# A change to a kernel

A Trainium2 kernel in Tile. Each change is traced through the code before it is run; then its result is given, and at the end why.

## The inputs

From the reference program:

~~~python
kernel_name = 'mk_perceiver_d2_seqx_r4_8e91da'
~~~

The reference program's inputs, by name, type and shape:

~~~text
x: float32 [32, 64, 256]
ctx_1024: float32 [32, 1601, 256]
mask_BxS2_ik0: int32 [32, 1601]
L0_xattn_wq: float32 [256, 256]
L0_xattn_bq: float32 [256]
L0_xattn_wk: float32 [256, 256]
L0_xattn_bk: float32 [256]
L0_xattn_wv: float32 [256, 256]
L0_xattn_bv: float32 [256]
L0_xattn_wo: float32 [256, 256]
L0_xattn_bo: float32 [256]
L0_attn_basis_q: float32 [32, 256]
L0_attn_phase_q: float32 [256, 32]
L0_attn_amp_q: float32 [256, 32]
L0_attn_basis_k: float32 [32, 256]
L0_attn_phase_k: float32 [256, 32]
L0_attn_amp_k: float32 [256, 32]
L0_attn_basis_v: float32 [32, 256]
L0_attn_phase_v: float32 [256, 32]
L0_attn_amp_v: float32 [256, 32]
L0_attn_basis_o: float32 [32, 256]
L0_attn_phase_o: float32 [256, 32]
L0_attn_amp_o: float32 [256, 32]
L0_ffn_Wg: float32 [256, 1]
L0_ffn_Wq: float32 [256, 256]
L0_ffn_Wk: float32 [256, 256]
L0_ffn_Wv: float32 [256, 256]
L0_ffn_Wo: float32 [256, 256]
L1_xattn_q_w: float32 [256, 256]
L1_xattn_q_b: float32 [256]
L1_xattn_k_w: float32 [256, 256]
L1_xattn_k_b: float32 [256]
L1_xattn_v_w: float32 [256, 256]
L1_xattn_v_b: float32 [256]
L1_attn_ln_gamma: float32 [256]
L1_attn_ln_beta: float32 [256]
L1_attn_w_qkv: float32 [256, 3072]
L1_attn_w_out: float32 [1024, 256]
L1_attn_log_temp: float32 [1]
L1_ffn_Wq: float32 [256, 512]
L1_ffn_bq: float32 [512]
L1_ffn_bn_gamma: float32 [64]
L1_ffn_bn_beta: float32 [64]
L1_ffn_sub_key0: float32 [32, 32]
L1_ffn_sub_key1: float32 [32, 32]
L1_ffn_expert_down: float32 [256, 256]
L1_ffn_expert_up: float32 [256, 256]
~~~

## The kernel

This version passes the check below. Parts that the changes do not touch are left out, as marked.

~~~python
import math
from contextlib import ExitStack
import concourse.bass as bass
import concourse.tile as tile
from concourse import bass_isa, mybir
from concourse._compat import with_exitstack
from concourse.masks import make_identity
F32 = mybir.dt.float32
F32R = mybir.dt.float32r
BF16 = mybir.dt.bfloat16
I32 = mybir.dt.int32
AF = mybir.ActivationFunctionType
ALU = mybir.AluOpType
AX = mybir.AxisListType
PSUM = bass.MemoryType.PSUM
DRAM = bass.MemoryType.DRAM
P = 128
NB, NQ, D = 32, 64, 256
NT = NB * NQ // P
NTOK = NB * NQ
NG = NB // 4
NK = 1601
NCH = (NK + P - 1) // P
NKP = NCH * P
NKE = NK + 1
KEYGROUPS = [(0, 3), (3, 3), (6, 3), (9, 2), (11, 2)]
KG = 3 * P
NATGROUPS = [(0, 401), (401, 400), (801, 400), (1201, 400)]
PARTS = (0, 0, 0, 1, 1, 2)
QPARTS = (0, 1, 2, 0, 1, 0)
NH = 32
INNER = 1024
MAGIC = 12582912.0
NEG = -1.0e30
def drain(steps):
    while True:
        try:
            next(steps)
        except StopIteration as end:
            return end.value
class Kernel:
    def __init__(self, ctx, tc, ins, out):
# ... lines 43 to 45 left out
        self.const = ctx.enter_context(tc.tile_pool(name="const", bufs=1))
        self.X = self.const.tile([P, NT, D], F32, tag="X", name="X")
        self.ident = self.const.tile([P, P], F32, tag="ident", name="ident")
        make_identity(nc, self.ident)
        self.identb = self.const.tile([P, P], BF16, tag="identb", name="identb")
        nc.vector.tensor_copy(self.identb, self.ident)
        self.mhalf = self.const.tile([P, 64], F32, tag="mhalf", name="mhalf")
        nc.gpsimd.memset(self.mhalf, -0.5)
        self.sc = ctx.enter_context(tc.tile_pool(name="sa1_sc", bufs=1))
        keep = ctx.enter_context(tc.tile_pool(name="keep", bufs=1, space=DRAM))
        self.hd = keep.tile([P, NT, D], F32, tag="hd", name="hd")
        self.wid = keep.tile([2, P, 3 * INNER], BF16, tag="wid", name="wid")
        self.wod = keep.tile([P, 8, D], BF16, tag="wod", name="wod")
        self.mh = self.const.tile([P, NT], F32, tag="mh", name="mh")
    def evac(self, dst, src):
        self.flip ^= 1
        if self.flip:
            self.nc.scalar.copy(dst, src)
        else:
            self.nc.vector.tensor_copy(dst, src)
    def load_natural(self, dst, src):
        self.nc.sync.dma_start(dst, src.rearrange("(n p) m -> p n m", p=P))
    def load_cols(self, pool, src, n, name):
        t = pool.tile([P, n], F32, tag=name, name=name)
        with self.nc.allow_non_contiguous_dma(reason="a bias, once"):
            self.nc.sync.dma_start(t, src.rearrange("(n p) -> p n", p=P))
        return t
    def load_row(self, pool, src, n, name):
        t = pool.tile([P, n], F32, tag=name, name=name)
        self.nc.sync.dma_start(t, src.unsqueeze(0).to_broadcast([P, n]))
        return t
    def load_weight(self, pool, name):
        w = pool.tile([P, 2, D], F32, tag=name, name=name)
        self.load_natural(w, self.ins[name])
        return w
    def load_weight_T(self, pool, ps, name):
        raw = pool.tile([P, 2, D], F32, tag="wraw", name=f"raw_{name}", bufs=2)
        self.load_natural(raw, self.ins[name])
        w = pool.tile([P, 2, D], F32, tag=name, name=name)
        for ic in range(2):
            tp = ps.tile([P, 512], F32, tag="mm", name=f"tp_{name}_{ic}")
            for oc in range(2):
                self.nc.tensor.transpose(
                    tp[:, oc * P : (oc + 1) * P], raw[:, oc, ic * P : (ic + 1) * P], self.ident
                )
            self.evac(w[:, ic, :], tp[:, :D])
        return w
    def inv_sqrt(self, pool, var, eps, name):
        nc = self.nc
        shape = list(var.shape)
        v = pool.tile(shape, F32, tag="isq_v", name=f"{name}_v")
        y = pool.tile(shape, F32, tag="isq_y", name=f"{name}_y")
        t = pool.tile(shape, F32, tag="isq_t", name=f"{name}_t")
# ... lines 99 to 106 left out
    def norm_stats(self, pool, src, name):
        nc = self.nc
        st = pool.tile([P, NT, 6], F32, tag="ln_st", name=f"{name}_st")
        mv = pool.tile([P, NT, 2], F32, tag="ln_mv", name=f"{name}_mv")
        for t in range(NT):
            nc.vector.bn_stats(st[:, t, :], src[:, t, :])
            nc.vector.bn_aggr(mv[:, t, :], st[:, t, :])
        return mv, self.inv_sqrt(pool, mv[:, :, 1], 1e-5, name)
    def layernorm_T(self, pool, ps, dst, name):
        nc = self.nc
        mv, rstd = self.norm_stats(pool, self.X, name)
        for g in range(4):
            xn = pool.tile([P, 4, D], F32, tag="ln_xn", name=f"{name}_xn{g}", bufs=2)
# ... lines 120 to 125 left out
            for cc in range(2):
                tp = ps.tile([P, 512], F32, tag="mm", name=f"{name}_tp{g}_{cc}")
# ... lines 128 to 132 left out
    def project(self, ps, w, xT, col, n, name):
        t = ps.tile([P, 512], F32, tag="mm", name=name)
        for cc in range(2):
            self.nc.tensor.matmul(
                t[:, :n], w[:, cc, col : col + P], xT[:, cc, :], start=(cc == 0), stop=(cc == 1)
            )
        return t
    def power(self, pool, v, name):
        nc = self.nc
        shape = list(v.shape)
        y = pool.tile(shape, F32, tag="rq_y", name=f"{name}_y")
        t = pool.tile(shape, F32, tag="rq_t", name=f"{name}_t")
        nc.gpsimd.tensor_tensor(y, v, self.mhalf[:, : shape[1]], ALU.pow)
        nc.gpsimd.tensor_tensor(t, y, y, ALU.mult)
        nc.gpsimd.tensor_tensor(t, t, v, ALU.mult)
        nc.gpsimd.tensor_scalar(t, t, -0.5, 1.5, ALU.mult, ALU.add)
        nc.gpsimd.tensor_tensor(y, y, t, ALU.mult)
        return y
    def rsqrt(self, pool, var, eps, name):
        v = pool.tile(list(var.shape), F32, tag="rq_v", name=f"{name}_v")
        self.nc.gpsimd.tensor_scalar(v, var, eps, None, ALU.add)
        return self.power(pool, v, name)
    def split_fp32r(self, pool, src, name, tag):
        nc = self.nc
        hi = pool.tile(list(src.shape), F32R, tag=f"{tag}_hi", name=f"{name}_hi")
        lo = pool.tile(list(src.shape), F32R, tag=f"{tag}_lo", name=f"{name}_lo")
        nc.vector.tensor_copy(hi, src)
        nc.vector.tensor_tensor(lo, src, hi.bitcast(F32), ALU.subtract)
        return hi, lo
    def cosine(self, pool, dst, ph, name, tags):
# ... lines 163 to 167 left out
        n = pool.tile(shape, F32, tag=tags[0], name=f"{name}_n")
        r = pool.tile(shape, F32, tag=tags[1], name=f"{name}_r")
# ... lines 170 to 177 left out
    WNAMES = (
# ... lines 179 to 181 left out
    def load_x(self, t, n):
        xin = self.ins["x"].rearrange("b q d -> (b q) d").rearrange("(t p) d -> p t d", p=P)
        self.nc.sync.dma_start(self.X[:, t : t + n, :], xin[:, t : t + n, :])
    def biases(self, wp, n, which):
        b = self.WNAMES[n][3]
        got = []
        for x in which:
            full = self.ins[b % x if n else b + x]
            if x == "v":
                got.append(self.load_row(wp, full, D, f"b{x}{n}"))
            else:
                got.append(self.load_cols(wp, full, 2, f"b{x}{n}"))
        return got
    def stream_setup(self, wp, bg, bank):
# ... lines 196 to 201 left out
        self.wT = wp.tile([P, D], F32, tag="wT", name="wT")
        self.woT = wp.tile([NH, D], F32, tag="woT", name="woT")
        self.basT = wp.tile([P, 2, P], F32, tag="basT", name="basT")
        ph = bg.tile([P, 2, 4 * NH], F32, tag="kz", name="ph")
        am = bg.tile([P, 2, 4 * NH], F32, tag="pT", name="am")
        bas = bg.tile([P, D], F32, tag="kT", name="bas")
# ... lines 208 to 215 left out
        self.own = wp.tile([P, 8], F32, tag="own", name="own")
# ... lines 217 to 219 left out
        self.blk = wp.tile([P, P], F32, tag="blk", name="blk")
# ... lines 221 to 223 left out
        self.blkb = wp.tile([P, P], BF16, tag="blkb", name="blkb")
        nc.vector.tensor_copy(self.blkb, self.blk)
        yield
        self.eye = wp.tile([P, NQ], F32, tag="eye", name="eye")
        nc.vector.tensor_tensor(self.eye, self.ident[:, :64], self.ident[:, 64:], ALU.add)
        tri = bg.tile([P, P], F32, tag="oT", name="tri")
# ... lines 230 to 234 left out
        self.tri = wp.tile([P, NQ], F32, tag="tri", name="tri64")
# ... lines 236 to 238 left out
        self.v2 = wp.tile([P, 4, 8, 32], F32, tag="v2", name="v2")
        nc.gpsimd.memset(self.v2, 0.0)
        nc.gpsimd.memset(self.v2[:, :, :, 16:17], 1.0)
        w = bg.tile([P, 2, 4 * NH], F32, tag="e", name="w_holo")
# ... lines 243 to 260 left out
        for cc in range(2):
# ... lines 262 to 266 left out
        for c0 in (0, half):
            n = min(half, NK - c0)
            mi = bg.tile([NB, half], I32, tag="kz", name=f"mi{c0}")
# ... lines 270 to 272 left out
            mf = bg.tile([NB, half], BF16, tag="pT", name=f"mf{c0}")
# ... lines 274 to 276 left out
    def temperature(self):
        nc, sc = self.nc, self.sc
        lt = sc.tile([P, 1], F32, tag="lt", name="sa1_lt")
# ... lines 280 to 284 left out
        tr = sc.tile([P, 1], F32, tag="tr", name="sa1_tr")
        tg = sc.tile([P, 1], F32, tag="tg", name="sa1_tg")
# ... lines 287 to 295 left out
    def affine_grids(self, bg):
        nc = self.nc
        self.gb = []
        for i, x in enumerate(("gamma", "beta")):
# ... lines 300 to 305 left out
            m = self.sc.tile([P, 1], F32, tag="gb_m", name=f"sa1_{x}_m")
# ... lines 307 to 309 left out
            t = bg.tile([P, D], F32, tag="sp", name=f"sa1_{x}_t")
# ... lines 311 to 315 left out
    def weight_pieces(self, which):
        if which == "L1_attn_w_qkv":
            return [
                (self.ins[which][i * P : (i + 1) * P, c : c + 256], self.wid[i, :, c : c + 256])
                for i in range(2) for c in range(0, 3 * INNER, 256)
            ]
        return [
            (
                self.ins[which][i * P : (i + 1) * P, :], self.wod[:, i, :]
            )
            for i in range(8)
        ]
    def weight_max(self, bg, which, got):
        nc = self.nc
        for i, (src, _) in enumerate(self.weight_pieces(which)):
            shape = [P] + list(src.shape)[1:]
            w = bg.tile(shape, F32, tag="sp", name=f"{which}_a{i}")
# ... lines 333 to 340 left out
    def weight_grid(self, which, got):
        m = self.all_max(self.sc, got, f"{which}_am")
        yield
        yield
        self.wscale[which] = yield from self.grid_steps(self.sc, m, f"{which}_g")
        yield
    def weight_round(self, bg, which):
        nc = self.nc
        for i, (src, dst) in enumerate(self.weight_pieces(which)):
            shape = [P] + list(src.shape)[1:]
            w = bg.tile(shape, F32, tag="sp", name=f"{which}_b{i}")
# ... lines 352 to 354 left out
            r = bg.tile(shape, BF16, tag="spr", name=f"{which}_r{i}")
# ... lines 356 to 361 left out
    def twice_normed(self, small, bg, t):
        nc = self.nc
        h = bg.tile([P, D], F32, tag="sp", name=f"sa1_h{t}")
        for i, src in enumerate((self.X[:, t, :], h)):
            name = f"sa1_n{i}_{t}"
            st = small.tile([P, 2, 6], F32, tag="st", name=f"{name}_st")
            mv = small.tile([P, 2, 2], F32, tag="mv", name=f"{name}_mv")
# ... lines 369 to 383 left out
    def stream(self):
        nc, tc, ins = self.nc, self.tc, self.ins
        with ExitStack() as ctx:
            def pool(tag, bufs=1, **kw):
                return ctx.enter_context(tc.tile_pool(name=f"st_{tag}", bufs=bufs, **kw))
# ... lines 389 to 405 left out
            self.rows = dram.tile([NB, 3, NKP], BF16, tag="rows", name="rows")
            self.wscale = {}
            acc = ps_a.tile([P, 8, NQ], F32, tag="acc", name="acc")
            nc.vector.memset(acc, 0.0)
            def layer(b):
                return b // NB
            def nrows(b):
                return (96, 98) if layer(b) == 0 else (97, 99)
            banks = [0, 0]
            def bank(name):
                banks[0] += 1
                banks[1] ^= 1
                return ps_m.tile([P, 512], F32, tag=f"mm{banks[1]}", name=name)
            def normed(g, name):
                x = self.X[:, 2 * g : 2 * g + 2, :]
                st = small.tile([P, 2, 6], F32, tag="st", name=f"{name}_st{g}")
                mv = small.tile([P, 2, 2], F32, tag="mv", name=f"{name}_mv{g}")
                for t in range(2):
                    nc.vector.bn_stats(st[:, t, :], x[:, t, :])
                    nc.vector.bn_aggr(mv[:, t, :], st[:, t, :])
                rstd = self.rsqrt(small, mv[:, :, 1], 1e-5, f"{name}_rs{g}")
                yield
                yield
                xn = bg.tile([P, 2, D], F32, tag="xn", name=f"{name}_xn{g}")
                for t in range(2):
                    nc.vector.tensor_scalar(
                        xn[:, t, :], x[:, t, :], mv[:, t, 0:1], rstd[:, t : t + 1],
                        ALU.subtract, ALU.mult,
                    )
                yield
                tp = bank(f"{name}_xt{g}")
                for cc in range(2):
                    for t in range(2):
                        nc.tensor.transpose(
                            tp[:, (2 * cc + t) * P : (2 * cc + t + 1) * P],
                            xn[:, t, cc * P : (cc + 1) * P], self.ident,
                        )
                xT = bg.tile([P, 2, 2 * P], F32, tag="xT", name=f"{name}_xT{g}")
                nc.scalar.copy(xT, tp.rearrange("p (c n) -> p c n", c=2))
                yield
                return xT
            def project(dst, w, xT, name):
                t = bank(name).rearrange("p (c n) -> p c n", c=2)
                for oc in range(2):
                    for cc in range(2):
                        nc.tensor.matmul(
                            t[:, oc, :], w[:, cc, oc * P : (oc + 1) * P], xT[:, cc, :],
                            start=(cc == 0), stop=(cc == 1),
                        )
                return t
            qsts = {}
            def queries(n, g):
# ... lines 458 to 462 left out
                qf = bg.tile([P, 2, 2 * P], F32, tag="qf", name=f"{name}_qf{g}")
# ... lines 464 to 469 left out
                qs = bg.tile([P, 3, 2, 2 * P], BF16, tag="e", name=f"{name}_qs{g}")
# ... lines 471 to 476 left out
                qd = dq.tile([3, D, 2 * P], BF16, tag="qd", name=f"{name}_qd{g}")
# ... lines 478 to 480 left out
                q = kq.tile([P, 16, 2 * P], BF16, tag="qst", name=f"{name}_qst{g}")
# ... lines 482 to 492 left out
            def heads_out(raw, name, f=""):
# ... lines 494 to 499 left out
                rs = small.tile([P, 16], F32, tag="rs", name=f"{name}_rc")
                nc.vector.reciprocal(rs, tp[:, :, 16])
                o = bg.tile([P, 16, 16], F32, tag=f + "o", name=f"{name}_o")
# ... lines 503 to 507 left out
            def flipped(o, name, f=""):
                tp = bank(f"{name}_oT").rearrange("p (c n) -> p c n", n=P)
                for c in range(2):
                    nc.tensor.transpose(tp[:, c, :], o[:, c * P : (c + 1) * P], self.ident)
                oT = bg.tile([P, 2, P], F32, tag=f + "oT", name=f"{name}_oTs")
                nc.scalar.copy(oT, tp[:, :2, :])
                yield
                return oT
            def finish(n, t):
                name = f"xa{n}_{t}"
                raw = bg.tile([P, 8, NQ], F32, tag="fraw", name=f"{name}_raw")
# ... lines 519 to 537 left out
            def attention(g, name, qT, kT, mask, out):
                def own_keys(t, c):
                    kz = bg.tile([P, 2, 8, NQ], F32, tag="kz", name=f"{name}_kz{g}_{t}_{c}")
                    for b in range(2):
                        nc.gpsimd.tensor_tensor(
                            kz[:, b],
                            kT[:, c, (2 * t + b) * NQ : (2 * t + b + 1) * NQ]
                            .unsqueeze(1).to_broadcast([P, 8, NQ]),
                            self.own.unsqueeze(2).to_broadcast([P, 8, NQ]), ALU.mult,
                        )
                        yield
                    return kz
                for t in range(2):
                    e = bg.tile([P, 2, 8, NQ], F32, tag="e", name=f"{name}_e{g}_{t}")
                    kz = yield from own_keys(t, 0)
                    for c in range(2):
# ... lines 554 to 567 left out
                        mx = small.tile([P, 8], F32, tag="mx8", name=f"{name}_mx{g}_{t}_{c}")
# ... lines 569 to 577 left out
                    pT = bg.tile([P, 8, P], F32, tag="pT", name=f"{name}_pT{g}_{t}")
# ... lines 579 to 599 left out
                    raw = bg.tile([P, 8, NQ], F32, tag="kz", name=f"{name}_raw{g}_{t}")
# ... lines 601 to 620 left out
            def self0(g):
# ... lines 622 to 628 left out
                rT = bg.tile([3 * NH, 2 * P], F32, tag="oT", name=f"sa0_rT{g}")
# ... lines 630 to 637 left out
                qT = bg.tile([P, 2, 2 * P], F32, tag="qf", name=f"sa0_qT{g}")
# ... lines 639 to 646 left out
                kT = bg.tile([P, 2, 2 * P], F32, tag="kT", name=f"sa0_kT{g}")
# ... lines 648 to 651 left out
                def out(t, oT):
# ... lines 653 to 658 left out
                    ro = bg.tile([NH, P], F32, tag="ro", name=f"sa0_rs{g}_{t}")
# ... lines 660 to 667 left out
            def ffn0(g):
# ... lines 669 to 676 left out
                def two(tag):
                    return small.tile([P, 2], F32, tag=f"ff_{tag}", name=f"ff0_{tag}{g}")
                def wide(tag, dt=F32):
                    return bg.tile([P, 2, NQ], dt, tag=f"ff_{tag}", name=f"ff0_{tag}{g}")
# ... lines 681 to 726 left out
                qT = bg.tile([P, 2, 2 * P], F32, tag="qf", name=f"ff0_qT{g}")
# ... lines 728 to 730 left out
                kT = bg.tile([P, 2, 2 * P], F32, tag="kT", name=f"ff0_kT{g}")
# ... lines 732 to 736 left out
                def out(t, oT):
                    ao = bank(f"ff0_ao{g}_{t}")
                    for c in range(2):
                        nc.tensor.matmul(
                            ao[:, :D], oT[:, c, :], self.wff[3][:, c, :],
                            start=(c == 0), stop=(c == 1),
                        )
                    x = self.X[:, 2 * g + t, :]
                    nc.vector.scalar_tensor_tensor(
                        x, ao[:, :D], gsel[:, t : t + 1], x, ALU.mult, ALU.add
                    )
                    yield
                yield from attention(g, "ff0", qT, kT, mask, out)
            def load(b, g):
                c0, n = KEYGROUPS[g]
                raw = inp.tile([P, 2, KG], F32, tag="raw", name=f"raw{b}_{g}")
                nc.sync.dma_start(
                    raw[:, :, : n * P],
                    ins["ctx_1024"][b % NB, :, c0 * P : (c0 + n) * P].rearrange(
                        "(c p) n -> p c n", p=P
                    ),
                )
                return raw
            def split(b, g, raw):
                n = KEYGROUPS[g][1] * P
                hi = inp.tile([P, 2, KG], F32R, tag="chi", name=f"chi{b}_{g}")
                lo = inp.tile([P, 2, KG], F32R, tag="clo", name=f"clo{b}_{g}")
                nc.vector.tensor_copy(hi[:, :, :n], raw[:, :, :n])
                nc.gpsimd.tensor_tensor(
                    lo[:, :, :n], raw[:, :, :n], hi[:, :, :n].bitcast(F32), ALU.subtract
                )
                return hi, lo
            kds, vs, ksts = {}, {}, {}
            seq = [(b, g) for b in range(2 * NB) for g in range(len(KEYGROUPS))]
            def weight(n, x):
                raw = inp.tile([P, 2, D], F32, tag="raw", name=f"wraw{n}_{x}")
                self.load_natural(raw, ins[self.WNAMES[n][x]])
                return raw
            def cut(raw, n, x):
                return self.split_fp32r(wp, raw, f"w{n}_{x}", f"w{x}")
            def projections():
# ... lines 778 to 782 left out
                for i, (b, g) in enumerate(seq):
# ... lines 784 to 793 left out
                    if g == 0:
                        kds[b] = dkv.tile([3, D, NKP], BF16, tag="kd", name=f"kd{b}")
                        vs[b] = []
                    v = vp_.tile(
# ... lines 798 to 806 left out
                    ks = work.tile([P, 3, 2, KG], BF16, tag="ks", name=f"ks{b}_{g}")
                    r = work.tile([P, 2, KG], F32, tag="kr", name=f"kr{b}_{g}", bufs=1)
# ... lines 809 to 854 left out
            PER_BATCH = sum(
                12 * max(min(n * P, NKE - c0 * P), P) + 6 * D * n for c0, n in KEYGROUPS
            )
            def fetch(u):
                b, q4 = divmod(u, 4)
                first, NA = (1, 98) if layer(b) == 0 else (0, 99)
                k = kp_.tile([P, 4, NKE], BF16, tag="kst", name=f"kst{u}")
# ... lines 862 to 873 left out
            def tokens(u):
                b, q4 = divmod(u, 4)
                return qsts[b // 4], 4 * q4, slice((b % 4) * NQ, (b % 4 + 1) * NQ)
            def maxima(u):
                q, h0, tok = tokens(u)
                k = ksts[u]
                NR, NA = nrows(u // 4)
                mx = small.tile([P, 2, 4], F32, tag="mx", name=f"mx{u}")
                mm = small.tile([P, 2, 3], BF16, tag="mm", name=f"mm{u}")
                nc.gpsimd.memset(mm[:, :, 0:1], 1.0)
                for p in range(2):
                    for g, (k0, n) in enumerate(NATGROUPS):
                        sp = ps_n.tile([P, 512], F32, tag="sp", name=f"sp{u}_{p}_{g}")
# ... lines 887 to 893 left out
                neg = small.tile([P, 2], F32, tag="neg", name=f"neg{u}")
# ... lines 895 to 898 left out
                rp = ps_t.tile([P, 512], F32, tag="tp", name=f"rp{u}")
# ... lines 900 to 909 left out
            def probabilities(u, i):
                q, h0, tok = tokens(u)
                k = ksts[u]
                NA = nrows(u // 4)[1]
                two = min(2, NCH - 2 * i)
                m = min(P, NK - 2 * i * P)
                sp = ps_t.tile([P, 2, 4, NQ], F32, tag="tp", name=f"tp{u}_{i}")
# ... lines 917 to 923 left out
                e = pt.tile([P, 2, 4, NQ], F32, tag="e", name=f"e{u}_{i}")
                nc.scalar.activation(e[:m, :two], sp[:m, :two], AF.Exp)
                return e
            def weighted(u, i, e):
                b, q4 = divmod(u, 4)
                slot = 2 * q4 + b % 2
                v = vs[b]
                for c in range(2 * i, min(2 * i + 2, NCH)):
                    m = min(P, NK - c * P)
                    for h in range(4):
                        nc.tensor.matmul(
                            acc[32 * h : 32 * h + 17, slot, :], v[c][:m, 4 * q4 + h, :],
                            e[:m, c - 2 * i, h, :], start=(c == 0), stop=(c == NCH - 1),
                        )
            NU = 2 * NB * 4
            proj = projections()
            made = [0]
            def keys_values(target, slack=0.0):
                while made[0] < target * PER_BATCH and (
                    banks[0] < 2 or made[0] < (target - slack) * PER_BATCH
                ):
                    got = next(proj, None)
                    if got is None:
                        return
                    made[0] += got
            ends, spare, groups, current = [], [], [], []
            def prepare():
                yield from self.affine_grids(bg)
                for which, n in (("L1_attn_w_qkv", 24), ("L1_attn_w_out", 8)):
                    got = self.sc.tile([P, n], F32, tag=f"wm{n}", name=f"{which}_m")
                    yield from self.weight_max(bg, which, got)
                    yield from self.weight_grid(which, got)
                    yield from self.weight_round(bg, which)
                yield from self.temperature()
# ... lines 958 to 970 left out
            def group_step():
                while current or groups:
                    if not current:
                        groups.sort(key=lambda x: x[0])
                        current.append(groups.pop(0)[1])
                    if next(current[0], True) is None:
                        return
                    current.pop()
# ... lines 979 to 981 left out
            self.wq = wp.tile([P, 2, D], F32, tag="wq", name="wq")
            self.load_natural(self.wq, ins[self.WNAMES[0][0]])
            self.bq, self.bk, self.bv = self.biases(wp, 0, "q"), self.biases(wp, 0, "k"), []
            ones = bg.tile([NB, NKP], BF16, tag="e", name="ones")
# ... lines 986 to 998 left out
            LEAD = 1.5
# ... lines 1000 to 1041 left out
    def all_max(self, pool, cols, name):
        nc = self.nc
        part = pool.tile([P, 1], F32, tag="am_part", name=f"{name}_part")
        got = pool.tile([P, 1], F32, tag=name, name=name)
        nc.vector.tensor_reduce(part, cols, AX.X, ALU.max)
        nc.gpsimd.partition_all_reduce(got, part, P, bass_isa.ReduceOp.max)
        return got
    def grid_steps(self, pool, m, name):
        nc = self.nc
        m2 = pool.tile([P, 1], F32, tag="gr_m", name=f"{name}_m")
        f = pool.tile([P, 1], F32, tag="gr_f", name=f"{name}_f")
        c = pool.tile([P, 1], F32, tag="gr_c", name=f"{name}_c")
        s = pool.tile([P, 1], F32, tag=f"{name}_s", name=f"{name}_s")
        inv = pool.tile([P, 1], F32, tag=f"{name}_i", name=f"{name}_i")
# ... lines 1056 to 1060 left out
        for _ in range(3):
# ... lines 1062 to 1066 left out
    def grid(self, pool, m, name):
        return drain(self.grid_steps(pool, m, name))
    def times(self, pool, a, b, name):
        t = pool.tile([P, 1], F32, tag=name, name=name)
        self.nc.vector.tensor_tensor(t, a, b, ALU.mult)
        return t
    def below(self, pool, k, name):
        c = pool.tile([P, 1], F32, tag=name, name=name)
        self.nc.vector.tensor_scalar(c, k, 1.0, 0.5, ALU.min, ALU.mult)
        self.nc.vector.tensor_scalar(c, c, -0.5, None, ALU.add)
        return c
    def exact_exp(self, pool, x, name):
        nc = self.nc
        n = pool.tile([P, 1], F32, tag="ex_n", name=f"{name}_n")
        r = pool.tile([P, 1], F32, tag="ex_r", name=f"{name}_r")
        p = pool.tile([P, 1], F32, tag="ex_p", name=f"{name}_p")
        e = pool.tile([P, 1], I32, tag="ex_e", name=f"{name}_e")
# ... lines 1084 to 1098 left out
    def l1_self(self, one, qk):
        nc, tc, sc = self.nc, self.tc, self.sc
        temp = self.temp
        with ExitStack() as ctx:
            keep = ctx.enter_context(tc.tile_pool(name="sa1_keep", bufs=1))
            small = ctx.enter_context(tc.tile_pool(name="sa1_small", bufs=2))
            psum = ctx.enter_context(tc.tile_pool(name="sa1_ps", bufs=1, space=PSUM))
            wout = keep.tile([P, 8, D], BF16, tag="wout", name="sa1_wout")
            v2 = keep.tile([P, NB, 512], BF16, tag="v2", name="sa1_v2")
            rz = keep.tile([P, NT, 2, 8], F32, tag="rz", name="sa1_rz")
            negb = keep.tile([P, P], BF16, tag="negb", name="sa1_negb")
            hw = ctx.enter_context(ExitStack())
            hwp = hw.enter_context(tc.tile_pool(name="sa1_hw", bufs=1, side="right"))
            hT = hwp.tile([P, 2, NTOK], BF16, tag="hT", name="sa1_hT")
            wi = hwp.tile([P, 2, 3 * INNER], BF16, tag="wi", name="sa1_wi")
            first = hw.enter_context(ExitStack())
            h_pool = first.enter_context(tc.tile_pool(name="sa1_h", bufs=1))
            ctx.enter_context(tc.manual_schedule())
            turns = {}
            def two(name, tags=(0, 1, 2, 3)):
                turns[tags] = turns.get(tags, -1) + 1
                tag = tags[turns[tags] % len(tags)]
                return psum.tile([P, 1024], F32, tag=f"ps{tag}", name=name)
            def whole(name, shape, dt=F32):
                return fl.tile(shape, dt, tag=name.split("@")[0], name=f"sa1_{name}")
            h = h_pool.tile([P, NT, D], F32, tag="h", name="sa1_h")
# ... lines 1125 to 1131 left out
            fl = first.enter_context(tc.tile_pool(name="sa1_hf", bufs=2))
# ... lines 1133 to 1155 left out
            fl = hw.enter_context(tc.tile_pool(name="sa1_fl", bufs=3, side="right"))
# ... lines 1157 to 1184 left out
            mx = sc.tile([P, 48], F32, tag="mxq", name="sa1_mxq")
# ... lines 1186 to 1199 left out
            c1 = self.below(sc, k1, "sa1_c1")
            def scaled(n, x, k, c, share):
                t = whole(f"fi@s{n}", list(x.shape))
                if n % share == share - 1:
                    nc.vector.tensor_scalar(t, x, k, c, ALU.mult, ALU.add)
                else:
                    nc.scalar.activation(t, x, AF.Identity, bias=c, scale=k)
                return t
            def floored(t, dst):
                nc.vector.tensor_scalar(dst, t, MAGIC, MAGIC, ALU.add, ALU.subtract)
# ... lines 1210 to 1218 left out
            fl = ctx.enter_context(tc.tile_pool(name="sa1_fl2", bufs=3))
            def e(t):
                return qk[:, t].rearrange("p s a n -> p (s a n)").bitcast(F32)
            def dots(t, name, tags=(0, 1, 2, 3)):
                d = two(name, tags).rearrange("p (j a k) -> p j a k", j=2, k=NQ)
                for p in range(8):
                    for b2 in range(2):
                        n = slice(b2 * NQ, (b2 + 1) * NQ)
                        for j in range(2):
                            r = slice(64 * j, 64 * j + 64)
                            nc.tensor.matmul(
                                d[n, j, p, :], qk[r, t, 0, p, n], qk[r, t, 1, p, n],
                                start=True, stop=True,
                            )
                return d.rearrange("p j a k -> p (j a) k")
            mx = sc.tile([P, NT], F32, tag="mxd", name="sa1_mxd")
# ... lines 1235 to 1246 left out
            for t in range(NT + 2):
                if t + 1 < NT:
                    held[t + 1] = dots(t + 1, f"sa1_dq{t + 1}", (0, 1))
                if t < NT:
# ... lines 1251 to 1254 left out
                    top = small.tile([P, 16], F32, tag="top", name=f"sa1_top{t}")
                    tr = small.tile([P, 16], F32, tag="tr", name=f"sa1_topr{t}")
                    tb = small.tile([P, 16], F32, tag="tb", name=f"sa1_topb{t}")
                    tn = small.tile([P, 16], BF16, tag="tn", name=f"sa1_topn{t}")
# ... lines 1259 to 1297 left out
            mx = sc.tile([P, NT], F32, tag="mxo", name="sa1_mxo")
# ... lines 1299 to 1357 left out
            mf = sc.tile([P, NT // 4], F32, tag="mxf", name="sa1_mxf")
# ... lines 1359 to 1390 left out
            for g in range(4):
                y = whole(f"{'y' if g < 3 else 'fi'}@f{g}", [P, 4, D])
                for i in (slice(0, 2), slice(2, 4)) if g == 0 else (slice(0, 4),):
                    nc.scalar.activation(y[:, i], fps[g][:, i], AF.Identity, scale=k4)
                ys.append(y)
            def add(t, n):
                r = whole(f"r@f{t}", [P, 4, D], BF16)[:, :n, :]
                b = whole(f"b@f{t}", [P, 4, D], BF16)[:, :n, :]
                y = ys[t // 4][:, t % 4 : t % 4 + n, :]
                nc.vector.tensor_scalar(r, y, MAGIC, MAGIC, ALU.add, ALU.subtract)
                nc.vector.tensor_tensor(b, y, r, ALU.is_lt)
                nc.vector.tensor_tensor(r, r, b, ALU.subtract)
                x = self.X[:, t : t + n, :]
                nc.vector.scalar_tensor_tensor(x, r, s_f, x, ALU.mult, ALU.add)
            return self.pk_front(ctx, qk, add, two)
    NE, NKEY, PAD = 256, 32, 36
    SENT, HIT = -1.0e30, 1.0e30
    def pk_setup(self, one, psum):
        nc, ins, NKEY = self.nc, self.ins, self.NKEY
        def tile(name, shape):
            return one.tile(shape, F32, tag=name, name=f"pk_{name}")
# ... lines 1412 to 1414 left out
        self.wqx = tile("wqx", [P, 2, 512])
        self.dT = tile("dT", [P, 2, D])
        self.swap = tile("swap", [P, P])
        self.gam, self.bet = tile("gam", [P, 1]), tile("bet", [P, 1])
# ... lines 1419 to 1426 left out
        for i in range(2):
            h = slice(64 * i, 64 * i + 64)
            nc.sync.dma_start(self.gam[h], ins["L1_ffn_bn_gamma"].unsqueeze(1))
            nc.sync.dma_start(self.bet[h], ins["L1_ffn_bn_beta"].unsqueeze(1))
        self.load_natural(self.up, ins["L1_ffn_expert_up"])
        yield
# ... lines 1433 to 1459 left out
        for ic in range(2):
            for oc in range(2):
# ... lines 1462 to 1464 left out
                )
        nc.scalar.copy(self.dT, tp[:, :512].rearrange("p (c e) -> p c e", c=2))
        yield
    def pk_product(self, gp, hT, G, g, ec):
        nc = self.nc
        for cc in range(2):
            nc.tensor.matmul(
                gp, self.dT[:, cc, ec * P : (ec + 1) * P],
                hT[:, cc, g * 512 : (g + 1) * 512], start=(cc == 0), stop=(cc == 1),
            )
        nc.scalar.activation(G[:, ec, g * 512 : (g + 1) * 512], gp, AF.Gelu)
    def pk_front(self, ctx, qk, add, two):
        nc, tc = self.nc, self.tc
        small = ctx.enter_context(tc.tile_pool(name="pk_fs", bufs=2))
        work = ctx.enter_context(tc.tile_pool(name="pk_fw", bufs=2))
        flat = qk.rearrange("p t s a n -> p (t s a n)").bitcast(F32)
        hT = flat[:, : 2 * NTOK].rearrange("p (c n) -> p c n", c=2)
        qT = flat[:, 2 * NTOK : 6 * NTOK].rearrange("p (c n) -> p c n", c=4)
        G = flat[:, 6 * NTOK :].rearrange("p (c n) -> p c n", c=2)
        st = small.tile([P, 4, 4, 6], F32, tag="st", name="pk_st")
        def banks(name):
            return two(name).rearrange("p (i n) -> p i n", i=2)
        def normed(t, n):
            st = small.tile([P, 4, 6], F32, tag="lst", name=f"pk_lst{t}")
            mv = small.tile([P, 4, 2], F32, tag="lmv", name=f"pk_lmv{t}")
            for i in range(n):
                nc.vector.bn_stats(st[:, i, :], self.X[:, t + i, :])
                nc.vector.bn_aggr(mv[:, i, :], st[:, i, :])
            rstd = self.rsqrt(small, mv[:, :n, 1], 1e-5, f"pk_ln{t}")
            xn = work.tile([P, 4, D], F32, tag="xn", name=f"pk_xn{t}")
            if t == 0:
                for i in range(n):
                    nc.vector.tensor_scalar(
                        xn[:, i, :], self.X[:, t + i, :], mv[:, i, 0:1], rstd[:, i : i + 1],
                        ALU.subtract, ALU.mult,
                    )
                return xn
            off = small.tile([P, 4], F32, tag="off", name=f"pk_off{t}")
            nc.gpsimd.tensor_tensor(off[:, :n], mv[:, :n, 0], rstd, ALU.mult)
            nc.gpsimd.tensor_scalar(off[:, :n], off[:, :n], -1.0, None, ALU.mult)
            for i in range(n):
                nc.scalar.activation(
                    xn[:, i, :], self.X[:, t + i, :], AF.Identity,
                    bias=off[:, i : i + 1], scale=rstd[:, i : i + 1],
                )
            return xn
        def flipped(t, n, xn):
            tp = banks(f"pk_xt{t}")
            for cc in range(2):
                for i in range(n):
                    nc.tensor.transpose(
                        tp[:, cc, i * P : (i + 1) * P], xn[:, i, cc * P : (cc + 1) * P],
                        self.ident,
                    )
            nc.scalar.copy(hT[:, :, t * P : (t + n) * P], tp[:, :, : n * P])
        def queries(t, n, c2):
            sl = slice(t * P, (t + n) * P)
            q = banks(f"pk_q{t}_{c2}")
            for i in range(2):
                c = 2 * c2 + i
                for cc in range(2):
                    nc.tensor.matmul(
                        q[:, i, : n * P], self.wqx[:, cc, c * P : (c + 1) * P], hT[:, cc, sl],
                        start=(cc == 0), stop=(cc == 1),
                    )
                nc.scalar.activation(
                    qT[:, c, sl], q[:, i, : n * P], AF.Identity, bias=self.bqx[:, c : c + 1]
                )
        def query_stats(g):
            for c in range(4):
                nc.vector.bn_stats(st[:, c, g, :], qT[:, c, g * 512 : (g + 1) * 512])
        def products(g):
            gp = banks(f"pk_gp{g}")
            for ec in range(2):
                self.pk_product(gp[:, ec, :], hT, G, g, ec)
# ... lines 1540 to 1542 left out
        flipped(0, 2, xns[0])
        xns.append(normed(2, 2))
        add(4, 4)
        queries(0, 2, 0)
# ... lines 1547 to 1551 left out
        for g in range(4):
# ... lines 1553 to 1558 left out
            if g:
                queries(4 * g, 4, 1)
            else:
                queries(2, 2, 1)
            if g == 0:
                add(12, 4)
            query_stats(g)
        mv = small.tile([P, 8, 2], F32, tag="mv", name="pk_mv")
        for c in range(4):
            nc.vector.bn_aggr(mv[:, c, :], st[:, c].rearrange("p a b -> p (a b)"))
        def one(name):
            return small.tile([P, 1], F32, tag=name, name=f"pk_{name}")
# ... lines 1571 to 1574 left out
        products(0)
        nc.vector.tensor_copy(mv[:, 4:, :].rearrange("p c i -> p (c i)"), mp[:, :8])
        less, var, y, t = one("less"), one("var"), one("bn_y"), one("bn_t")
        dm = small.tile([P, 8], F32, tag="dm", name="pk_dm")
# ... lines 1579 to 1584 left out
        nc.vector.tensor_scalar(var, var, 0.125, 1e-5, ALU.mult, ALU.add)
        nc.gpsimd.tensor_tensor(y, var, self.mhalf[:, :1], ALU.pow)
        nc.vector.tensor_scalar(t, y, y, var, ALU.mult, ALU.mult)
        nc.vector.tensor_scalar(t, t, -0.5, 1.5, ALU.mult, ALU.add)
# ... lines 1589 to 1591 left out
        )
        return hT, qT, G
    def l1_ffn(self, hT, qT, G):
        nc, tc = self.nc, self.tc
        NE, NKEY, PAD, SENT, HIT = self.NE, self.NKEY, self.PAD, self.SENT, self.HIT
        with ExitStack() as ctx:
            big = ctx.enter_context(tc.tile_pool(name="pk_big", bufs=1))
            small = ctx.enter_context(tc.tile_pool(name="pk_small", bufs=2))
            work = ctx.enter_context(tc.tile_pool(name="pk_w", bufs=2))
            psum = ctx.enter_context(tc.tile_pool(name="pk_ps", bufs=2, space=PSUM))
            ctx.enter_context(tc.manual_schedule())
            n2 = big.tile([P, NT, 16], F32, tag="n2", name="pk_n2")
            ss = [big.tile([P, 16, PAD], F32, tag=f"s{i}", name=f"pk_s{i}") for i in range(3)]
            for s in ss:
                nc.gpsimd.memset(s[:, :, NKEY:], SENT)
            def bank(name, tag):
                return psum.tile([P, 512], F32, tag=tag, name=name, bufs=1 + (tag != "e"))
            def length(g, c):
                if c == 0:
                    nps[g] = psum.tile([P, 4, 4, 4], F32, tag="a", name=f"pk_np{g}", bufs=1)
                q = qT[:, c, g * 512 : (g + 1) * 512]
                q2 = work.tile([P, 512], F32, tag="q2", name=f"pk_q2{g}_{c}")
                nc.scalar.activation(q2, q, AF.Square, bias=self.shift, scale=self.scl)
                if g == 0:
                    nc.vector.tensor_scalar(q, q, self.scl, self.shift, ALU.mult, ALU.add)
                else:
                    nc.scalar.activation(q, q, AF.Identity, bias=self.shift, scale=self.scl)
                for i in range(4):
                    nc.tensor.matmul(
                        nps[g][:, i, c, :], q2[:, i * P : (i + 1) * P], self.grp,
                        start=True, stop=True,
                    )
            def rooted(g):
                v = n2[:, 4 * g : 4 * g + 4, :].rearrange("p t g -> p (t g)")
                nc.scalar.activation(v, nps.pop(g).rearrange("p i c g -> p (i c g)"), AF.Sqrt)
            def inverted(g):
                v = n2[:, 4 * g : 4 * g + 4, :].rearrange("p t g -> p (t g)")
                nc.vector.tensor_scalar(v, v, 1e-12, None, ALU.max)
                nc.vector.reciprocal(v, v)
            def scores(t):
                sp = bank(f"pk_sp{t}", "b")
                for c in range(4):
                    nc.tensor.matmul(
                        sp[:, c * P : (c + 1) * P], qT[:, c, t * P : (t + 1) * P], self.kbd,
                        start=True, stop=True,
                    )
                raw = work.tile([P, 16, NKEY], F32, tag="sraw", name=f"pk_sraw{t}")
                nc.scalar.copy(raw.rearrange("p g k -> p (g k)"), sp)
                raws[t] = raw
            def scaled(t):
                nc.gpsimd.tensor_tensor(
                    ss[t % 3][:, :, :NKEY], raws.pop(t),
                    n2[:, t, :].unsqueeze(2).to_broadcast([P, 16, NKEY]), ALU.mult,
                )
            def raised(t):
                w = work.tile([P, 16, NKEY], F32, tag="w", name=f"pk_wt{t}", bufs=3)
                nc.scalar.activation(w, ss[t % 3][:, :, :NKEY], AF.Exp)
                return w
            def chosen(t, w):
                s = ss[t % 3]
                m8 = work.tile([P, 16, 8], F32, tag="m8", name=f"pk_m8{t}")
                for g in range(16):
                    nc.vector.max(m8[:, g, :], s[:, g, :NKEY])
                nc.vector.memset(m8[:, :, 4:], SENT)
                hit = work.tile([P, 16, PAD], F32, tag="hit", name=f"pk_hit{t}")
                for g in range(16):
                    nc.vector.match_replace(hit[:, g, :], m8[:, g, :], s[:, g, :], HIT)
                later(t)
                nc.vector.scalar_tensor_tensor(
                    w, hit[:, :, :NKEY], HIT, w, ALU.is_equal, ALU.mult
                )
                z = work.tile([P, 8, 2], F32, tag="z", name=f"pk_z{t}")
                nc.vector.tensor_reduce(z.rearrange("p h s -> p (h s)"), w, AX.X, ALU.add)
                nc.vector.reciprocal(z, z)
                w4 = w.rearrange("p (h s) k -> p h s k", s=2)
                past = work.tile([P, 8], F32, tag="past", name=f"pk_past{t}")
                nc.vector.tensor_reduce(past, w4[:, :, 0, 8:], AX.X, ALU.add)
                w0 = work.tile([P, 8, 8], F32, tag="w0", name=f"pk_w0{t}")
                zz = work.tile([P, 8], F32, tag="zz", name=f"pk_zz{t}")
                nc.vector.tensor_tensor(zz, z[:, :, 0], z[:, :, 1], ALU.mult)
                nc.vector.tensor_tensor(past, past, z[:, :, 0], ALU.mult)
                nc.vector.tensor_tensor(
                    w0, w4[:, :, 0, :8], zz.unsqueeze(2).to_broadcast([P, 8, 8]), ALU.mult
                )
                rest = work.tile([P, 1], F32, tag="rest", name=f"pk_rest{t}")
                nc.vector.tensor_reduce(rest, past, AX.X, ALU.add)
                pr = work.tile([P, 8, 8, NKEY], F32, tag="pr", name=f"pk_pr{t}")
                for h in range(8):
                    eng = nc.vector if t == NT - 1 and h % 2 else nc.gpsimd
                    eng.tensor_tensor(
                        pr[:, h], w0[:, h, :].unsqueeze(2).to_broadcast([P, 8, NKEY]),
                        w4[:, h, 1, :].unsqueeze(1).to_broadcast([P, 8, NKEY]), ALU.mult,
                    )
                last = pr[:, 0, 7, NKEY - 1 :]
                nc.gpsimd.tensor_tensor(last, last, rest, ALU.add)
                return pr
            outv = self.out.rearrange("b q d -> (b q) d").rearrange("(t p) d -> t p d", p=P)
            def summed(t):
                wps[t] = bank(f"pk_we{t}", "c")
                prf = prs.pop(t).rearrange("p h i k -> p h (i k)")
                for ec in range(2):
                    for h in range(8):
                        nc.tensor.matmul(
                            wps[t][:, ec * P : (ec + 1) * P], prf[:, h, ec * P : (ec + 1) * P],
                            self.ident, start=(h == 0), stop=(h == 7),
                        )
            def weighted(t):
                aT = work.tile([P, 2, P], F32, tag="aT", name=f"pk_aT{t}")
                nc.vector.tensor_tensor(
                    aT, wps.pop(t)[:, :D].rearrange("p (c n) -> p c n", c=2),
                    G[:, :, t * P : (t + 1) * P], ALU.mult,
                )
                aTs[t] = aT
            def applied(t):
                aT = aTs.pop(t)
                ops[t] = bank(f"pk_op{t}", "d")
                for ec in range(2):
                    nc.tensor.matmul(
                        ops[t][:, :D], aT[:, ec, :], self.up[:, ec, :],
                        start=(ec == 0), stop=(ec == 1),
                    )
            def finished(t):
                y = work.tile([P, D], F32, tag="y", name=f"pk_y{t}")
                nc.vector.tensor_tensor(y, ops.pop(t)[:, :D], self.X[:, t, :], ALU.add)
                nc.sync.dma_start(outv[t], y)
            def later(t):
                if 0 <= t - 3:
                    finished(t - 3)
                if 0 <= t - 2 < NT:
                    weighted(t - 2)
            raws, nps, ws, prs, wps, aTs, ops = {}, {}, {}, {}, {}, {}, {}
            for c in range(4):
                length(0, c)
            rooted(0)
            inverted(0)
            def raise_(t):
                ws[t] = raised(t)
            for t in range(-2, NT + 3):
                g, c = divmod(t + 6, 4)
                steps = [lambda: length(g, c)] if g < 4 else []
                if t + 2 < NT:
                    steps.append(lambda: scores(t + 2))
                if 0 <= t + 1 < NT:
                    steps.append(lambda: raise_(t + 1))
                for step in reversed(steps) if t < 0 else steps:
                    step()
                if -1 <= t <= 4:
                    i = t + 3
                    self.pk_product(bank(f"pk_gp{i}", "e"), hT, G, i // 2, i % 2)
                if g < 4 and c == 3:
                    rooted(g)
                if t != 0 and t + 2 < NT:
                    scaled(t + 2)
                if 0 <= t < NT:
                    prs[t] = chosen(t, ws.pop(t))
                    if g < 4 and c == 3:
                        inverted(g)
                elif t >= NT:
                    later(t)
                if t == 0:
                    scaled(2)
                if 1 <= t <= NT:
                    summed(t - 1)
                if 2 <= t <= NT + 1:
                    applied(t - 2)
    def run(self):
        self.stream()
        with self.tc.tile_pool(name="pk_one", bufs=1) as one:
            held = one.tile([P, NT, 2, 8, P], BF16, tag="qk", name="sa1_qk")
            self.l1_ffn(*self.l1_self(one, held))
@with_exitstack
def kernel_body(ctx: ExitStack, tc: tile.TileContext, ins: dict, out: bass.AP):
    Kernel(ctx, tc, ins, out).run()
def kernel(**inputs):
# ... lines 1766 to 1770 left out
    for name, value in inputs.items():
# ... lines 1772 to 1778 left out
        ins[name] = nc.dram_tensor(
            f"in_{name}_dram", a.shape, mybir.dt.from_np(a.dtype), kind="ExternalInput"
        ).ap()
    out = nc.dram_tensor("out_0_dram", (NB, NQ, D), F32, kind="ExternalOutput").ap()
# ... lines 1783 to 1787 left out
~~~

## The check

Each version is built for the chip and then run in the instruction-level simulator with its race detector on. The run must end, and the outputs must be finite and agree with the reference within bounds. A version can fail by a data race, a semaphore race, a deadlock, NaN or inf, wrong values, a read of memory that it has not written, or a refusal by the build. The simulator fills memory that was never written with NaN and refuses most reads of bytes that still belong to an earlier tile. Tile gives a tile its slot at its first write; tiles of one tag take their slots in the order in which the code first writes them, while other ready work may be reordered; a deadlock over slots is found when the kernel is built. The race detector takes semaphore waits and drains, with what follows from them, as order. Queue order serves between TensorE's matmuls and transposes, except in the row-tile case below; on another engine it does not order a compute instruction's write after an earlier compute instruction's read, whatever the distance. It also counts as data races, when nothing orders them, two engines on one PSUM bank and 32-partition quadrant, reads included; two matmuls from different row tiles of one tiling mode into one bank and quadrant; and two Pool instructions in which different Q7 cores both read or both write the same 16 partitions, the cores being counted from each operand's start partition. A wait on an engine's compute instruction covers its earlier compute instructions. Most reads of SBUF or PSUM bytes last written under another tensor's name are refused, padding included.

## Change 1, to the kernel above

~~~diff
--- before.py
+++ after.py
@@ -1465,14 +1465,16 @@
                 )
         nc.scalar.copy(self.dT, tp[:, :512].rearrange("p (c e) -> p c e", c=2))
         yield
-    def pk_product(self, gp, hT, G, g, ec):
+    def pk_products(self, gp, hT, G, g, ecs):
         nc = self.nc
-        for cc in range(2):
-            nc.tensor.matmul(
-                gp, self.dT[:, cc, ec * P : (ec + 1) * P],
-                hT[:, cc, g * 512 : (g + 1) * 512], start=(cc == 0), stop=(cc == 1),
-            )
-        nc.scalar.activation(G[:, ec, g * 512 : (g + 1) * 512], gp, AF.Gelu)
+        sl = slice(g * 512, (g + 1) * 512)
+        for i, ec in enumerate(ecs):
+            for cc in range(2):
+                nc.tensor.matmul(
+                    gp[:, i, :], self.dT[:, cc, ec * P : (ec + 1) * P], hT[:, cc, sl],
+                    start=(cc == 0), stop=(cc == 1),
+                )
+        nc.scalar.activation(G[:, ecs[0] : ecs[-1] + 1, sl], gp, AF.Gelu)
     def pk_front(self, ctx, qk, add, two):
         nc, tc = self.nc, self.tc
         small = ctx.enter_context(tc.tile_pool(name="pk_fs", bufs=2))
@@ -1533,10 +1535,6 @@
         def query_stats(g):
             for c in range(4):
                 nc.vector.bn_stats(st[:, c, g, :], qT[:, c, g * 512 : (g + 1) * 512])
-        def products(g):
-            gp = banks(f"pk_gp{g}")
-            for ec in range(2):
-                self.pk_product(gp[:, ec, :], hT, G, g, ec)
         add(0, 2)
         xns = [normed(0, 2)]
         add(2, 2)
@@ -1572,7 +1570,7 @@
         nc.tensor.matmul(
             mp[:, :8], self.swap, mv[:, :4, :].rearrange("p c i -> p (c i)"), start=True, stop=True
         )
-        products(0)
+        self.pk_products(banks("pk_gp0"), hT, G, 0, (0, 1))
         nc.vector.tensor_copy(mv[:, 4:, :].rearrange("p c i -> p (c i)"), mp[:, :8])
         less, var, y, t = one("less"), one("var"), one("bn_y"), one("bn_t")
         dm = small.tile([P, 8], F32, tag="dm", name="pk_dm")
@@ -1610,7 +1608,7 @@
                 if c == 0:
                     nps[g] = psum.tile([P, 4, 4, 4], F32, tag="a", name=f"pk_np{g}", bufs=1)
                 q = qT[:, c, g * 512 : (g + 1) * 512]
-                q2 = work.tile([P, 512], F32, tag="q2", name=f"pk_q2{g}_{c}")
+                q2 = work.tile([P, 512], F32, tag="q2", name=f"pk_q2{g}_{c}", bufs=4)
                 nc.scalar.activation(q2, q, AF.Square, bias=self.shift, scale=self.scl)
                 if g == 0:
                     nc.vector.tensor_scalar(q, q, self.scl, self.shift, ALU.mult, ALU.add)
@@ -1715,37 +1713,42 @@
                 nc.vector.tensor_tensor(y, ops.pop(t)[:, :D], self.X[:, t, :], ALU.add)
                 nc.sync.dma_start(outv[t], y)
             def later(t):
+                if t % 4 == 2 and t < NT - 2:
+                    inverted(t // 4 + 1)
                 if 0 <= t - 3:
                     finished(t - 3)
                 if 0 <= t - 2 < NT:
                     weighted(t - 2)
             raws, nps, ws, prs, wps, aTs, ops = {}, {}, {}, {}, {}, {}, {}
+            def raise_(t):
+                ws[t] = raised(t)
+            def loaded(f):
+                x = small.tile([P, 1], F32, tag="none", name="pk_none")
+                nc.scalar.activation(x, self.mhalf[:, :1], f)
+            loaded(AF.Square)
             for c in range(4):
                 length(0, c)
             rooted(0)
             inverted(0)
-            def raise_(t):
-                ws[t] = raised(t)
             for t in range(-2, NT + 3):
                 g, c = divmod(t + 6, 4)
-                steps = [lambda: length(g, c)] if g < 4 else []
-                if t + 2 < NT:
-                    steps.append(lambda: scores(t + 2))
                 if 0 <= t + 1 < NT:
-                    steps.append(lambda: raise_(t + 1))
-                for step in reversed(steps) if t < 0 else steps:
-                    step()
+                    raise_(t + 1)
+                if t < 0:
+                    scores(t + 2)
+                if g < 4:
+                    length(g, c)
+                if 0 <= t < NT - 2:
+                    scores(t + 2)
                 if -1 <= t <= 4:
                     i = t + 3
-                    self.pk_product(bank(f"pk_gp{i}", "e"), hT, G, i // 2, i % 2)
+                    self.pk_products(bank(f"pk_gp{i}", "e").unsqueeze(1), hT, G, i // 2, (i % 2,))
                 if g < 4 and c == 3:
                     rooted(g)
                 if t != 0 and t + 2 < NT:
                     scaled(t + 2)
                 if 0 <= t < NT:
                     prs[t] = chosen(t, ws.pop(t))
-                    if g < 4 and c == 3:
-                        inverted(g)
                 elif t >= NT:
                     later(t)
                 if t == 0:
~~~

### Trace

**Step 1. The hunks in order.**
- `pk_product` becomes `pk_products(gp, hT, G, g, ecs)`. Matmuls go to `gp[:, i, :]`, and one `Gelu` activation writes `G[:, ecs[0] : ecs[-1] + 1, sl]`.
- In `pk_front`, `products` is removed and the call becomes `self.pk_products(banks("pk_gp0"), hT, G, 0, (0, 1))`.
- Tag `q2` in pool `pk_w` goes from 2 slots to 4.
- `later(t)` gains `if t % 4 == 2 and t < NT - 2: inverted(t // 4 + 1)`, which touches `n2`.
- `raise_` moves up, and `loaded(AF.Square)` writes a `[P, 1]` tile of tag `none` in `pk_small`.
- The step list becomes straight code: raise, scores if `t < 0`, length, scores if `0 <= t < NT - 2`.
- The gelu call in the loop passes `bank(...).unsqueeze(1)` and `(i % 2,)`.
- The `inverted(g)` after `chosen` is removed.

**Step 2. `pk_products` with two products.**
`banks` returns `two(name)` viewed as `[P, 2, 512]`. That is 1024 fp32, or 4 KiB per partition: two PSUM banks.
Each matmul targets `gp[:, i, :]`, 512 fp32, so one bank each, with `start` on the first of each pair. The accumulation groups lie in different banks, so neither `start` clears the other's bits.
May one activation read 1024 elements across the two banks? The Trainium skill (Advanced Engine Details) says TRN2 can read multiple PSUM banks with a single instruction, and `flipped` does so with `tp[:, :, : n * P]` at n = 4.
The output `G[:, 0:2, 0:512]` has shape `[P, 2, 512]`, matching the input. The matmul writes precede the read through `gp`, a tracked tile. Nothing fails here.

**Step 3. `pk_products` with one product.**
`bank(f"pk_gp{i}", "e").unsqueeze(1)` is `[P, 1, 512]`. A tile accepts `unsqueeze` directly, as `self.own.unsqueeze(2)` shows.
At t = -1, i = 2: g = 1, ecs = (0,), output `G[:, 0:1, 512:1024]`. At t = 4, i = 7: g = 3, ecs = (1,), output `G[:, 1:2, 1536:2048]`.
Together with the front's g = 0, all eight pieces of `G` are written, as before the change. `weighted(4)`, the first use of g = 1, is emitted at t = 6, after both pieces.

**Step 4. `q2` with four slots.**
A slot is 512 × 4 = 2 KiB, so growth is 4 KiB.
The large parts open at that time are X 16 KiB, qk 64 KiB, and `pk_w` about 45 KiB: 8 for q2, 4 sraw, 6 w, 4.5 hit, 16 pr, 2 aT, 2 y and small tiles. Setup tiles and `ss` add roughly 20 KiB. The visible parts stay far from 208 KiB.

**Step 5. `loaded(AF.Square)`.**
The input `self.mhalf[:, :1]` was set by the memset in `__init__`. The output `x` is never read. One 4-byte column per partition is legal for ScalarE. It is harmless to values.

**Step 6. The new order of raise, length and scores.**
- t = -2: t + 1 = -1, so no raise; `scores(0)`, `length(1, 0)`, then `scaled(0)`.
- t = -1: `raise_(0)` reads `ss[0]`, written by `scaled(0)`; then `scores(1)`, `length(1, 1)`, `scaled(1)`.
- t = 0: `raise_(1)`, `length(1, 2)`, `scores(2)`, `chosen(0)`, then `scaled(2)` at the end.
- t = 1: `raise_(2)` reads `ss[2]`, present; `length(1, 3)`, `scores(3)`, `rooted(1)`, `scaled(3)`, `chosen(1)`.
- t = 13: `raise_(14)`, `scores(15)`, `scaled(15)`. t = 14: `raise_(15)`, no scores.

For t ≥ 0 the raise now precedes length and scores. It needs only `ss[(t + 1) % 3]`, whose scaling was emitted in the previous trip. Tag `w` has three slots and at most two are live. `scores(4)` at t = 2 follows all of `length(1, ·)`, so `qT` is already normalised there. The order stands.

**Step 7. When is group g inverted, and who reads it first?**
`rooted(g)` runs when c == 3: t + 6 = 4g + 3, so g = 1 at t = 1, g = 2 at t = 5, g = 3 at t = 9. It leaves the square root of the summed squares in `n2[:, 4g : 4g + 4, :]`.
Before the change `inverted(g)` followed `chosen` in the same trip, t = 1, 5, 9.
After the change it is in `later`, called from inside `chosen(t, ...)`:
- t = 2: `inverted(1)`; t = 6: `inverted(2)`; t = 10: `inverted(3)`.
- t = 14 fails `t < NT - 2`, and t = 18 also fails.

Each group is thus inverted exactly once, one trip later than before.
The reader is `scaled(t + 2)`, which multiplies by `n2[:, t, :]` of its own argument. Tile 4, the first of group 1, is scaled by the trip with t + 2 = 4, that is t = 2.
Does trip 2 invert before it scales? The loop reads:

`if t != 0 and t + 2 < NT: scaled(t + 2)`
`if 0 <= t < NT: prs[t] = chosen(t, ws.pop(t))`

So `scaled(4)` is written first, and `inverted(1)` follows inside `chosen(2)`. The exception that puts scaling after `chosen` is only `if t == 0: scaled(2)`.

**Step 8. What that read returns.**
At `scaled(4)`, `n2[:, 4, :]` holds the norm, not its reciprocal. The Pool multiply forms raw × norm in place of raw / norm.
The later VectorE write in `inverted(1)` is a write after a read on tracked tile `n2`. Tile orders it after the Pool read, so there is no race, and it cannot move ahead to repair the value.
Trip 6 does the same with `scaled(8)` before `inverted(2)`, and trip 10 with `scaled(12)` before `inverted(3)`. Tiles 5–7, 9–11 and 13–15 read the reciprocal.

**Step 9. Finite or not, and does it matter?**
The affected scores are too large by norm², over the 32 channels of a group after batch norm, so a factor of some tens if its scale is near one and its shift near zero. A positive factor per row and group keeps the ranking, so `match_replace` still selects the same four keys.
But `raised(4)` takes `Exp` of the inflated scores with no maximum subtracted. The four selected weights become far more peaked than in the reference, and they pass through `pr`, `summed`, `weighted` and `applied` into `y`.
Could `Exp` overflow? The key preparation behind `kbd` is in the left-out part of `pk_setup`. The correct version takes a bare `Exp` of scores divided by the query norm, which suits bounded scores; a factor of some tens would then usually stay below the overflow point near 88. Inf remains a lesser possibility.

**Step 10. Forecast.**
The `pk_products` views, the `q2` slots, the dummy activation and the reordered steps all hold. The delayed `inverted` reaches tiles 4, 8 and 12 after their `scaled` on every schedule. The run should end, unraced, with 384 of the 2048 tokens given wrong expert weights. Wrong finite values are expected first, with inf from `Exp` as the second possibility.

Verdict before the run: it gives wrong values (chance of passing: 4 in 100).

### Result

The version produced NaN or inf.

~~~text
NonfiniteError: dt.float32@pk_s1_71814_set:[[576, 128], [36, 16], [1, 32]]_acted has 458 nonfinite elements, 0.6988525390625%
~~~

## Trying a fix

Steps 7 to 9 found it. `pk_s1` is `ss[1]`, the slot of tile 4; 128 × 16 × 32 is the Exp operand shape in `raised(4)`, and 458 of its 65536 elements are nonfinite. The repair inverts groups in trips 1, 5 and 9.

~~~diff
--- before.py
+++ after.py
@@ -1714,5 +1714,5 @@
                 nc.sync.dma_start(outv[t], y)
             def later(t):
-                if t % 4 == 2 and t < NT - 2:
+                if t % 4 == 1 and t < NT - 4:
                     inverted(t // 4 + 1)
                 if 0 <= t - 3:
~~~

`rooted(g)` precedes `chosen(t)` in trips 1, 5 and 9, so `later` inverts a finished root there, one trip before `scaled(4)`, `scaled(8)` and `scaled(12)`. The bound `NT - 4` excludes t = 13, which would address a fourth group beyond `n2`. No slot or bank is added. The remaining risk is a later fault that the stop at tile 4 hid; the retained order gives no sign of one. Chance of passing: 94 in 100.

The patched version passed the check.

The run confirms the order and the bound; the patched version was not run on a chip. The patch cures the fault: `inverted(g)` now precedes the scaling of its group. It gives up the one-trip delay and keeps the place inside `chosen`, after `match_replace`. The forecast's "a fourth group beyond `n2`" is off by one: `n2` holds four groups, 0 to 3, and `inverted(4)` would address a fifth. No other place needs mending.

## Why change 1 failed

The deciding rule is from the code: program order between a producer and its reader. `scaled(t + 2)` is written before `chosen(t, ws.pop(t))`, so the inversion of a group must be written before the first `scaled` that reads it. For an inversion placed inside `chosen`, that means the trip before the one that scales the group's first tile. In the first kernel `inverted(g)` followed `chosen(1)`, before trip 2. A chip would be harmed too, since the same program multiplies by the wrong factor; not run there.

The trace in hindsight. Steps 7 and 8 found the cause; step 9 ranked the symptoms wrongly. It said that a factor of some tens "would then usually stay below the overflow point near 88", assuming the correct scores to be small without putting a number on them.

With 32 channels per group after a batch norm, norm² is about 32 if the scale is near one and the shift near zero. The overflow point is then reached by a correct score of about 88 / 32, or 2.8. Nothing printed bounds the scores below that: `raised` subtracts no maximum, and a bare `Exp` on the correct score is safe up to about 88, so its presence is no evidence for scores under 2.8. One score above 88 / norm² in tile 4 is enough.

The message names the result of an activation inside the kernel, not an output, so an overflow in `raised(4)` is reported before any comparison of outputs. Step 10's "The run should end" was therefore false too, and it should have ranked inf first or level. The count of 384 affected tokens stands.

To carry over. When a moved step lets `Exp` read an unnormalised score, divide the overflow point by the size of the error factor and ask whether any of the thousands of entries can exceed the quotient, before choosing wrong values over inf.
